# A change to a kernel

A Trainium2 kernel in raw Bass. Each change is traced through the code before it is run; then its result is given, and at the end why.

## The inputs

From the reference program:

~~~python
kernel_name = 'mk_adj_resnorm_d2_adj_r2_2d63a9'
~~~

The reference program's inputs, by name, type and shape:

~~~text
x: float32 [3327, 128]
adj: float32 [3327, 3327]
L0_gnn_W1: float32 [64, 128]
L0_gnn_W2: float32 [64, 64]
L0_gnn_W3: float32 [64, 128]
L0_gnn_U1: float32 [2, 128, 128]
L0_gnn_U2: float32 [2, 128, 128]
L0_gnn_ln_g: float32 [128]
L0_gnn_ln_b: float32 [128]
L1_gnn_gat_W: float32 [3, 128, 128]
L1_gnn_gat_a: float32 [3, 256, 1]
L1_gnn_edge_Wih: float32 [384, 128]
L1_gnn_edge_Whh: float32 [384, 128]
L1_gnn_edge_bih: float32 [384]
L1_gnn_edge_bhh: float32 [384]
L1_gnn_node_Wih: float32 [384, 128]
L1_gnn_node_Whh: float32 [384, 128]
L1_gnn_node_bih: float32 [384]
L1_gnn_node_bhh: float32 [384]
~~~

## The kernel

This version passes the check below. Parts that the changes do not touch are left out, as marked.

~~~python
import math
from contextlib import ExitStack
import concourse.bass as bass
from concourse import mybir
F32 = mybir.dt.float32
I32 = mybir.dt.int32
BF16 = mybir.dt.bfloat16
ALU = mybir.AluOpType
ACT = mybir.ActivationFunctionType
AX = mybir.AxisListType
P = 128
NEG = -9.0e15
# ... lines 13 to 25 left out
SORTED = 48
# ... lines 27 to 31 left out
    def sb(name, shape, dt=F32):
        return ctx.enter_context(nc.sbuf_tensor(name, shape, dt))
    def ps(name, shape, dt=F32):
        return ctx.enter_context(nc.psum_tensor(name, shape, dt))
    def sem(name):
        return ctx.enter_context(nc.semaphore(name))
# ... lines 38 to 55 left out
def segment_tops(eng, src, width, cand, seg, begun=0):
# ... lines 57 to 70 left out
class Search:
# ... lines 72 to 77 left out
        self.width = width
# ... lines 79 to 132 left out
    def begin(self, eng, tiles=2):
# ... lines 134 to 138 left out
        last, tau = self.sorted[:, :, SORTED - 1], self.sorted[:, :, SORTED]
# ... lines 140 to 165 left out
    def solve_halving(self, eng, cand, halvings, low_bits=LOW_BITS, first_step=FIRST_STEP):
# ... lines 167 to 170 left out
        width = cand[0].shape[1]
# ... lines 172 to 234 left out
    def end(self, eng, both_ways, tiles=2, spills=False):
# ... lines 236 to 283 left out
        eng.tensor_scalar(all_of("scale"), all_of(strict), 2.0 ** -24, 1.0 - 2.0 ** -24, ALU.mult, ALU.add)
# ... lines 285 to 364 left out
        eng.tensor_scalar(one("scale"), one("strict"), 2.0 ** -24, 1.0 - 2.0 ** -24, ALU.mult, ALU.add)
# ... lines 366 to 396 left out
        eng.match_replace(out=self.work[:, :], in_to_replace=self.hits[:, k, 8 * n:8 * n + 8], in_values=src,
                          imm_value=BIG_E)
    def drop_ties(self, eng, k):
        eng.match_replace(out=self.work[:, ::-1], in_to_replace=self.drops[:, k, :], in_values=self.work[:, ::-1],
                          imm_value=-1.0)
# ... lines 402 to 405 left out
    def select(self, eng, k, e_pad, kind, flag, regs, both_ways, found=False, late=None):
# ... lines 407 to 465 left out
def layer0(nc, d, dims, H, ident):
    N, NP, T = dims
    PAIRS = T // 2
    CH = 512
    SEGS = [-(-NP // g) for g in SEG]
    NC = -(-NP // CH)
# ... lines 472 to 479 left out
    with ExitStack() as ctx:
        sb, ps, sem = scope(nc, ctx)
# ... lines 482 to 485 left out
        adj = [sb(f"adj{i}", [P, NP]) for i in range(2)]
# ... lines 487 to 491 left out
        rowmax, negmax, total, kept = (
# ... lines 493 to 497 left out
        UT = sb("UT", [P, 2, 2, P])
        qs = [sb(f"qs{i}", [P, P]) for i in range(2)]
        gate, pool_gate = sb("gate", [P, 1]), sb("pool_gate", [P, 1])
# ... lines 501 to 506 left out
        tr = [ps(f"tr{i}", [P, CH]) for i in range(2)]
# ... lines 508 to 525 left out
        adj_loaded = [sem(f"l0_adj_loaded{i}") for i in range(2)]
# ... lines 527 to 534 left out
        tr_ready = sem("l0_tr_ready")
# ... lines 536 to 556 left out
        def seq(step, p, slot):
            return (p + step * PAIRS) * 2 + slot
        def over_pairs(eng, pair, tail=1):
# ... lines 560 to 580 left out
        def over_pairs_with_rows(eng, pair, ahead=1):
# ... lines 582 to 591 left out
        def chunk(step, p, slot, c):
            base = PROJ + step * T * NC
            if step == 0 and at(p, 0):
                base = FIRST_PROJ
            if step == 1 and at(p, 0):
                return base + (slot * WHOLE + c if c < WHOLE else 2 * WHOLE + slot)
            return base + (p * 2 + slot) * NC + c
        def bank(step, p, slot, c):
            return chunk(step, p if isinstance(p, int) else 2, slot, c) % 2
        with nc.Block() as block:
            @block.sync
            def _(eng):
                for h in half_of:
                    eng.dma_start(W3T[:, h], d["W3T"]).then_inc(xt_loaded, 16)
                eng.dma_start(XT[:, :], d["x_t"]).then_inc(xt_loaded, 16)
                eng.dma_start(W1T[:, :], d["W1T"]).then_inc(in_loaded, 16)
                for h in half_of:
                    eng.dma_start(W2T[:, h], d["W2T"]).then_inc(in_loaded, 16)
                eng.dma_start(XR[0][:, :, 0:P], d["x_rows"]).then_inc(rows_loaded, 16)
                eng.dma_start(H[:, :, :], d["x_rows"]).then_inc(rows_loaded, 16)
                eng.dma_start(UT[:, 0, :, :], d["U1T"]).then_inc(rows_loaded, 16)
                eng.dma_start(UT[:, 1, :, :], d["U2T"]).then_inc(rows_loaded, 16)
                for hop in range(2):
                    with eng.Fori(0, PAIRS) as q:
                        for k in range(2):
                            eng.wait_ge(adj_free, seq(hop, q, k) + 1)
                            eng.dma_start(adj[k][:, :], d["adjT"][bass.ds((q * 2 + k) * P, P), :]).then_inc(adj_loaded[k], 16)
                eng.wait_ge(addedA, 2 * PAIRS)
                eng.wait_ge(addedR, UNITS)
            @block.gpsimd
            def _(eng):
# ... lines 623 to 731 left out
            def _(eng):
# ... lines 733 to 735 left out
                for step in range(2):
# ... lines 737 to 760 left out
                    def logits(p, k):
                        for c in range(NC):
                            logit(p, k, c)
                    def rows_of(u, hop, k):
# ... lines 765 to 770 left out
                        for j in range(T):
                            mm = eng.matmul(accR[:, :], adj[k][:, j * P:(j + 1) * P], xf[:, j, :],
# ... lines 773 to 779 left out
                    def turn_rows(u, s):
                        eng.wait_ge(rowR_ready, u * 2 + 2)
                        for k in range(2):
                            mm = eng.transpose(xt[:, k, :], rawR[s][k][:, 0:P], ident[:, :])
                        mm.then_inc(xtR_ready, 1)
                    def update_rows(u, hop):
                        eng.wait_ge(xTR_ready, u + 1)
                        for k in range(2):
                            mm = eng.matmul(zp[:, k, :], xT[:, k, :], UT[:, 0, hop, :], start=True, stop=True)
                        mm.then_inc(zR_ready, 1)
                    def turn_flags(p):
                        eng.wait_ge(flags_ready, turn_of(step, p) + 1)
                        eng.wait_ge(rowA_ready, seq(step, p, 0) + 1)
                        for k in range(1 if at(p, PAIRS) else 2):
                            mm = eng.transpose(flagT[:, k, :], find.flags[:, k:k + 1], ident[:, :])
                        if step == 1 and not at(p, PAIRS):
                            eng.matmul(slots, ones, find.counts[:, 1, :], start=True, stop=False)
                            mm = eng.matmul(slots, upto, find.counts[:, 0, :], start=False, stop=True)
                        mm.then_inc(flagT_ready, 1)
# ... lines 799 to 805 left out
                    def take_rows(p):
                        eng.wait_ge(slots_ready, p + 1)
                        for k in range(2):
                            mm = eng.matmul(taken, hot[k],
                                            XR[1][:, bass.ds(p * 2 + k, 1), :].rearrange("p a n -> p (a n)"),
                                            start=False, stop=at(p, PAIRS - 1) and k == 1)
                        mm.then_inc(taken_ready, 1)
                    def project_taken():
# ... lines 814 to 816 left out
                        eng.transpose(xt[:, 0, :], taken_rows[:, 0:P], ident[:, :]).then_inc(taken_turned, 1)
# ... lines 818 to 821 left out
                    def update_taken():
                        eng.wait_ge(rowA_ready, seq(step, PAIRS, 0) + 2)
                        eng.transpose(xt[:, 0, :], rowA[0][:, :], ident[:, :]).then_inc(xtA_ready, 1)
                        eng.wait_ge(xTA_ready, turn_of(step, PAIRS) + 1)
                        eng.matmul(zp[:, 0, :], xT[:, 0, :], UT[:, 1, step, :], start=True, stop=True).then_inc(zA_ready, 1)
                    def place_taken():
                        eng.wait_ge(home_ready, 1)
                        eng.wait_ge(lg_free, 2 + chunk(step, PAIRS, 0, NC - 1) + 1)
                        eng.wait_ge(wT_ready, (seq(step, PAIRS, 0) + 1) * NC)
                        eng.wait_ge(zsA_ready, turn_of(step, PAIRS) + 2)
                        for c in range(NC):
                            if c >= 4:
                                eng.wait_ge(placed_read, c - 3)
                            for t in range(c * 4, min(c * 4 + 4, T)):
                                mm = eng.matmul(place_banks[c % 4][:, (t % 4) * P:(t % 4 + 1) * P],
                                                home[:, t * P:(t + 1) * P], zsA[:, 0, :], start=True, stop=True)
                            mm.then_inc(placed, 1)
                    def attend_part(p, b, k, c):
# ... lines 840 to 842 left out
                        if c < NC:
                            sl = cols(c)
                            for j in range(sl.start // P, sl.stop // P):
                                o = j * P - sl.start
                                mm = eng.transpose(tr[(k * NC + c) % 2][:, o:o + P],
                                                   e[b][k][:, j * P:(j + 1) * P], ident[:, :])
                            mm.then_inc(tr_ready, 1)
                        if c > 0:
# ... lines 851 to 854 left out
                            for j in range(sl.start // P, sl.stop // P):
                                o = j * P - sl.start
                                mm = eng.matmul(accA[:, :], wT[(k * NC + c - 1) % 2][:, o:o + P], xa[:, j, 0:P],
                                                start=(j == 0), stop=(j == T - 1))
                            if c == NC:
                                mm.then_inc(accA_ready, 1)
                                eng.drain()
                                eng.sem_inc(wT_free, 1)
                            else:
                                mm.then_inc(wT_free, 1)
# ... lines 865 to 867 left out
                    def turn_attended(p):
                        eng.wait_ge(rowA_ready, seq(step, p, 1) + 2)
                        eng.wait_ge(zsA_ready, turn_of(step, p) + 1)
                        for k in range(2):
                            mm = eng.transpose(xt[:, k, :], rowA[k][:, :], ident[:, :])
                        mm.then_inc(xtA_ready, 1)
                    def update(p):
                        eng.wait_ge(xTA_ready, turn_of(step, p) + 1)
                        for k in range(2):
                            mm = eng.matmul(zp[:, k, :], xT[:, k, :], UT[:, 1, step, :], start=True, stop=True)
                        if step == 1:
                            mm.then_inc(zA_ready, 1)
# ... lines 880 to 967 left out
                    if step == 0:
# ... lines 969 to 981 left out
                        for c in range(1, NC):
                            eng.wait_ge(lg_free, 2 + chunk(0, 0, 1, NC - 1) + c + 1)
# ... lines 984 to 1011 left out
            def _(eng):
# ... lines 1013 to 1016 left out
                for step in range(2):
# ... lines 1018 to 1022 left out
                    def copy_logit_of(st, p, b, k, c):
                        sl = cols(c, N)
                        eng.wait_ge(lg_ready, chunk(st, p, k, c) + 1)
# ... lines 1026 to 1047 left out
                    def exps(p, b, k):
                        eng.wait_ge(negmax_ready, seq(step, p, k) + 1)
# ... lines 1050 to 1062 left out
                    def copy_rows_of(u, s, hop, k):
# ... lines 1064 to 1068 left out
                        else:
                            eng.activation(rawR[s][k][:, 0:P], accR[:, 0:P], ACT.Copy,
                                           scale=inv_sums[:, bass.ds((u - PAIRS) * 2 + k, 1)])\
# ... lines 1072 to 1085 left out
                    def copy_weights(p, k, c):
                        n = seq(step, p, k) * NC + c
                        sl = cols(c)
                        eng.wait_ge(tr_ready, n + 1)
# ... lines 1090 to 1093 left out
                    def copy_row(p, b, k):
                        if k == 0:
                            eng.wait_ge(addedA, turn_of(step, p))
                        eng.wait_ge(accA_ready, seq(step, p, k) + 1)
# ... lines 1098 to 1139 left out
                    def copy_taken():
# ... lines 1141 to 1147 left out
                        eng.wait_ge(qs_free, seq(step, PAIRS, 0) + 1)
# ... lines 1149 to 1238 left out
            def _(eng):
                flag = eng.alloc_register("round_flag")
# ... lines 1241 to 1251 left out
                for step in range(2):
                    def tops(p, b, k, begun=0):
                        eng.wait_ge(lg_free, 2 + chunk(step, p, k, NC - 1) + 1)
# ... lines 1255 to 1259 left out
                        eng.tensor_scalar(negmax[k], rowmax[k], -1.0, None, ALU.mult).then_inc(negmax_ready, 1)
# ... lines 1261 to 1349 left out
                    def find_homes():
# ... lines 1351 to 1359 left out
                        eng.wait_ge(tr_ready, seq(step, PAIRS - 1, 0) * NC)
# ... lines 1361 to 1365 left out
                    def taken_batch():
                        eng.wait_ge(lg_free, 2 + chunk(step, PAIRS, 0, NC - 1) + 1)
# ... lines 1368 to 1372 left out
                        eng.tensor_scalar(negmax[0], rowmax[0], -1.0, None, ALU.mult).then_inc(negmax_ready, 1)
# ... lines 1374 to 1400 left out
                    else:
                        ready = WHOLE * CH
                        for k in range(2):
                            eng.wait_ge(lg_free, 2 + chunk(1, 0, k, WHOLE - 1) + 1)
# ... lines 1405 to 1414 left out
def normalize_and_sum(nc, d, dims, H, ident, diag, epm, negs, first_adj, first_adj_loaded):
    N, NP, T = dims
    HEADS = 3
    BUFS = 4
    HALF = T // 2
    NC = -(-T // 4)
    with ExitStack() as ctx:
        sb, ps, sem = scope(nc, ctx)
# ... lines 1423 to 1430 left out
        adj = [sb(f"g_adj{i}", [P, NP]) for i in range(BUFS)]
        pos = [sb(f"pos{i}", [P, NP], BF16) for i in range(2)]
        neg = [sb(f"neg{i}", [P, NP], BF16) for i in range(2)]
        dblock = [sb(f"dblock{i}", [P, P]) for i in range(2)]
        dsum = [sb(f"dsum{i}", [P, 1]) for i in range(2)]
        WT = sb("gat_WT_s", [P, HEADS, P])
# ... lines 1437 to 1453 left out
        adj_loaded = [sem(f"g_adj_loaded{i}") for i in range(BUFS)]
# ... lines 1455 to 1459 left out
        diag_ready, mask_ready = sem("g_diag_ready"), sem("g_mask_ready")
# ... lines 1461 to 1476 left out
        with nc.Block() as block:
            @block.sync
            def _(eng):
                eng.dma_start(X[:, :, :], d["x_rows"]).then_inc(x_loaded, 16)
                eng.dma_start(shift[:, :], d["ln_b"].partition_broadcast(P)).then_inc(x_loaded, 16)
                eng.dma_start(gain[:, :], d["ln_g"].partition_broadcast(P)).then_inc(x_loaded, 16)
                eng.dma_start(WT[:, :, :], d["gat_WT"]).then_inc(loaded, 16)
                eng.dma_start(av[:, :, :], d["gat_a"]).then_inc(loaded, 16)
                def load(r, q):
                    t = r * BUFS + q
                    eng.wait_ge(adj_free, t + 1)
                    eng.dma_start(adj[q][:, :], d["adjT"][bass.ds(t * P, P), :]).then_inc(adj_loaded[q], 16)
                over_tiles(eng, load)
                eng.dma_start(first_adj[:, :], d["adj"][0:P, :]).then_inc(first_adj_loaded, 16)
                eng.wait_ge(hT_ready, NC)
                eng.dma_start(d["hT"], hT[:, :]).then_inc(stored, 16)
                most = NP - 2 * P
                eng.wait_ge(sums_copied, T)
                eng.dma_start(d["nsT"][:, 0:most], nsT[:, 0:most]).then_inc(stored, 16)
                eng.wait_ge(sums_copied, T + 2)
                eng.dma_start(d["nsT"][:, most:NP], nsT[:, most:NP]).then_inc(stored, 16)
                eng.wait_ge(stored, 48)
            @block.gpsimd
            def _(eng):
                eng.wait_ge(x_loaded, 48)
                for i in range(2):
                    eng.tensor_tensor(X[:, half(i), :], X[:, half(i), :],
                                      shift[:, :].unsqueeze(1).to_broadcast([P, HALF, P]), ALU.add)
                    eng.drain()
                    eng.sem_inc(x_shifted, 1)
            @block.tensor
            def _(eng):
# ... lines 1509 to 1511 left out
                for h in range(HEADS):
                    mm = eng.matmul(vp[:, h, :], WT[:, h, :], av[:, h, :], start=True, stop=True)
                mm.then_inc(v_summed, 1)
                for c in range(NC):
# ... lines 1516 to 1518 left out
                    for j in tiles_of(group(c)):
                        mm = eng.transpose(tp[c % 2][:, (j % 4) * P:(j % 4 + 1) * P], H[:, j, :], ident[:, :])
                    mm.then_inc(hT_turned, 1)
                def support(r, q):
# ... lines 1523 to 1525 left out
                    for j in range(T):
                        mm = eng.matmul(sp[k][:, :], H[:, j, :], adj[q][:, j * P:(j + 1) * P],
                                        start=(j == 0), stop=(j == T - 1))
                def project():
                    eng.wait_ge(hT_ready, NC)
                    eng.wait_ge(v_ready, 1)
                    for j in range(T):
                        mm = eng.matmul(yp[:, j, :], hT[:, j * P:(j + 1) * P],
                                        V[:, :, :].rearrange("p a b -> p (a b)"), start=True, stop=True)
                    mm.then_inc(y_summed, 1)
                def tile(r, q):
                    t, k = r * BUFS + q, q % 2
                    first = isinstance(r, int) and t == 0
# ... lines 1539 to 1543 left out
                    eng.wait_ge(mask_ready, t + 1)
# ... lines 1545 to 1554 left out
            def _(eng):
                eng.sem_inc(sums_copied, 2)
                def squares(n, i):
                    eng.wait_ge(mean_ready, 2 * n + i + 1)
                    for t in tiles_of(half(i)):
                        eng.activation(sq[:, t, :], H[:, t, :], ACT.Square, bias=negmean[:, t:t + 1],
                                       accum_out=var[:, t:t + 1])
                    eng.drain()
                    eng.sem_inc(squared, 1)
                def root(n, i):
                    eng.wait_ge(var_ready, 2 * n + i + 1)
                    eng.activation(var[:, half(i)], var[:, half(i)], ACT.Sqrt).then_inc(std_ready, 1)
                squares(0, 0)
                root(0, 0)
                squares(0, 1)
                root(0, 1)
                squares(1, 0)
                root(1, 0)
                squares(1, 1)
                root(1, 1)
                for c in range(NC):
                    n = min(512, NP - c * 512)
                    eng.wait_ge(hT_turned, c + 1)
                    eng.activation(hT[:, c * 512:c * 512 + n], tp[c % 2][:, 0:n], ACT.Copy).then_inc(hT_ready, 1)
                def copy_sums(r, q):
                    t, k = r * BUFS + q, q % 2
                    eng.wait_ge(sums_ready, t + 1)
                    eng.activation(nsT[:, bass.ds(t * P, P)], sp[k][:, :], ACT.Copy)
                    eng.activation(raw[:, bass.ds(t, 1), :], ep[k][:, :].unsqueeze(1), ACT.Copy)
                    eng.drain()
                    eng.sem_inc(sums_copied, 1)
                over_tiles(eng, copy_sums)
            @block.vector
            def _(eng):
# ... lines 1589 to 1599 left out
                def clear_diagonal(r, q):
                    t, k = r * BUFS + q, q % 2
                    eng.wait_ge(adj_loaded[q], (r + 1) * 16)
                    block_ = adj[q][:, bass.ds(t * P, P)]
                    eng.tensor_tensor(dblock[k][:, :], block_, ident[:, :], ALU.mult)
                    eng.drain()
                    eng.tensor_tensor(block_, block_, dblock[k][:, :], ALU.subtract)
                    eng.tensor_reduce(dsum[k][:, :], dblock[k][:, :], AX.X, ALU.add)
                    eng.drain()
                    eng.sem_inc(diag_ready, 1)
                    eng.tensor_copy(diag[:, bass.ds(t, 1)], dsum[k][:, :])
                def masks(r, q):
                    t, k = r * BUFS + q, q % 2
                    eng.wait_ge(mask_free, t + 1)
                    eng.tensor_scalar(pos[k][:, :], adj[q][:, :], 0.0, None, ALU.is_gt)
                    eng.tensor_scalar(neg[k][:, :], adj[q][:, :], 0.0, 0.0, ALU.is_lt, ALU.add,
                                      accum_out=negs[:, bass.ds(t, 1)])
                    eng.drain()
                    eng.sem_inc(mask_ready, 1)
# ... lines 1619 to 1638 left out
                clear_diagonal(0, 0)
# ... lines 1640 to 1646 left out
                masks(0, 0)
# ... lines 1648 to 1652 left out
                eng.tensor_tensor(y1[:, :, :], y0[:, :, :], Y[:, :, 0, :], ALU.subtract)
# ... lines 1654 to 1656 left out
                eng.tensor_tensor(y0[:, :, :], y1[:, :, :], Y[:, :, 1, :], ALU.subtract)
                eng.drain()
                eng.tensor_copy(Y[:, :, 2, :], y0[:, :, :]).then_inc(y_ready, 1)
                def tile(r, q):
                    if isinstance(r, int) and r == 0 and q == 0:
                        return
                    clear_diagonal(r, q)
                    masks(r, q)
# ... lines 1665 to 1670 left out
                eng.scalar_tensor_tensor(epm[:, :, :], esum[:, :, :], 0.2, esum[:, :, :], ALU.mult, ALU.max)
def gates_and_output(ctx, nc, d, dims, H, ident, diag, room, probs, banks, gs_stored, sup_copied):
    N, NP, T = dims
    CH = 512
    NC = -(-NP // CH)
    UNITS = 2 * NC
    sem = scope(nc, ctx)[2]
    free = [room[:, room.shape[1] - 1, :]] + probs
    used = [0] * len(free)
    def sb(n, name, shape):
        first, used[n] = used[n], used[n] + math.prod(shape[1:])
        part = free[n][:, first:used[n]]
        return part if len(shape) == 2 else part.rearrange("p (a b) -> p a b", b=shape[2])
    hT = room[:, 0, :]
    support = [room[:, 1 + g, :] for g in range(2)]
    OT = room[:, 3, :]
# ... lines 1687 to 1700 left out
    weights = sem("o_weights")
# ... lines 1702 to 1710 left out
    def width(c):
        return min(CH, NP - c * CH)
    def cols(c):
        return slice(c * CH, c * CH + width(c))
# ... lines 1715 to 1718 left out
    def early_loads(eng):
        for g, name in enumerate(("edge", "node")):
            eng.dma_start(Wi[g][:, :], d[f"{name}_WihT"]).then_inc(weights, 16)
            eng.dma_start(Wh[g][:, :], d[f"{name}_WhhT"]).then_inc(weights, 16)
            eng.dma_start(b_in[g][:, :], d[f"{name}_bihT"]).then_inc(weights, 16)
            eng.dma_start(b_h[g][:, :], d[f"{name}_bhhT"]).then_inc(weights, 16)
# ... lines 1725 to 1746 left out
    def products(eng):
        eng.wait_ge(weights, 16 * 8)
        for u in range(UNITS):
            c, g, i = u // 2, u % 2, u % 2
            rp, zp, inp, hnp = (t[:, 0:width(c)] for t in sums[i])
# ... lines 1752 to 1766 left out
        for c in range(NC):
# ... lines 1768 to 1774 left out
            for t in tiles(c):
                mm = eng.transpose(rows_bank(c)[:, (t % 4) * P:(t % 4 + 1) * P], OT[:, t * P:(t + 1) * P],
                                   ident[:, :])
            mm.then_inc(turned, 1)
    def gates(eng):
        eng.wait_ge(biases_ready, 1)
        for u in range(UNITS):
            c, g, i = u // 2, u % 2, u % 2
            n = width(c)
            rp, zp, inp, hnp = sums[i]
            eng.wait_ge(r_summed, u + 1)
            eng.activation(r[i][:, 0:n], rp[:, 0:n], ACT.Sigmoid, bias=b_rz[g][:, 0:1]).then_inc(r_ready, 1)
# ... lines 1787 to 1789 left out
            eng.activation(z[i][:, 0:n], zp[:, 0:n], ACT.Sigmoid, bias=b_rz[g][:, 1:2]).then_inc(z_ready, 1)
            eng.wait_ge(arg_ready, u + 1)
            eng.activation(s[i][:, 0:n], arg[i][:, 0:n], ACT.Sigmoid, scale=2.0, bias=b_new[g][:, :])\
               .then_inc(s_ready, 1)
        for c in range(NC):
            eng.wait_ge(mean_ready, c + 1)
            for t in tiles(c):
                eng.activation(sq[:, t, :], H[:, t, :], ACT.Square, bias=negmean[:, t:t + 1],
# ... lines 1798 to 1802 left out
    def blends(eng):
        eng.wait_ge(weights, 16 * 8)
# ... lines 1805 to 1809 left out
        def candidate(u):
            c, g, i = u // 2, u % 2, u % 2
            n = width(c)
# ... lines 1813 to 1819 left out
        def blend(u):
            c, g, i = u // 2, u % 2, u % 2
            n = width(c)
# ... lines 1823 to 1864 left out
def attention_and_gates(nc, d, dims, H, ident, diag, epm, negs, first_adj, first_adj_loaded):
    N, NP, T = dims
    HEADS = 3
    PAIRS = T // 2
    NC = -(-NP // 512)
    PER_PAIR = 2 * HEADS * NC
    BANKS = 6
    RING = 6
    LEAD = BANKS - 1
    order = [(k, h) for k in range(2) for h in range(HEADS)]
    with ExitStack() as ctx:
        sb, ps, sem = scope(nc, ctx)
# ... lines 1877 to 1883 stand in the diff
        dblock = sb("a_dblock", [P, P])
        mx = [sb(f"a_mx{i}", [P, 1]) for i in range(HEADS)]
        gate = sb("a_gate", [P, 1])
        negmax = [sb(f"a_negmax{i}", [P, 1]) for i in range(HEADS)]
        den = [sb(f"a_den{i}", [P, 1]) for i in range(HEADS)]
        inv = [sb(f"a_inv{i}", [P, 1]) for i in range(HEADS)]
        rows = sb("a_rows", [P, P])
        rowsT = sb("a_rowsT", [P, HEADS, P])
        gs = [sb(f"a_gs{i}", [P, P]) for i in range(2)]
        w = {"flags": sb("a_flags", [P, 32]), "flags_t": sb("a_flags_t", [P, 32]),
             "flag_max": sb("a_flag_max", [P, 1]), "flag_int": sb("a_flag_int", [P, 1], I32)}
# ... lines 1895 to 1900 stand in the diff
        eb_turned = sem("a_eb_turned")
        eb_copied = [sem(f"a_eb_copied{i}") for i in range(2)]
        logit_ready = sem("a_logit_ready")
        exp_ready = sem("a_exp_ready")
        inv_ready = sem("a_inv_ready")
        tr_ready = sem("a_tr_ready")
        pT_ready = sem("a_pT_ready")
        pT_free = sem("a_pT_free")
        acc_ready = sem("a_acc_ready")
        rows_ready = sem("a_rows_ready")
        rt_ready = sem("a_rt_ready")
        rowsT_ready = sem("a_rowsT_ready")
# ... lines 1913 to 1918 stand in the diff
        EB_BANKS = 4
        by_engine = [-(-EB_GROUPS // 2), EB_GROUPS // 2]
        def width(c):
            return min(512, NP - c * 512)
        def blocks(c):
            return range(4 * c, min(4 * c + 4, T))
        def seq(p, n):
# ... lines 1926 to 1931 stand in the diff
                pair(p, False, False)
            pair(PAIRS - 1, False, True)
        with nc.Block() as block:
            @block.sync
            def _(eng):
                for k in range(2):
                    eng.sem_inc(gs_stored[k], 16)
                eng.dma_start(W[:, :, :], d["gat_W"]).then_inc(loaded, 16)
                eng.dma_start(adj[1][:, :], d["adj"][P:2 * P, :]).then_inc(adj_loaded[1], 16)
                for c in range(NC):
                    sl = slice(c * 512, c * 512 + width(c))
                    eng.dma_start(adjT[:, sl], d["adjT"][0:P, sl]).then_inc(adjT_loaded[c], 16)
                def store(p, k):
                    t = p * 2 + k
                    eng.wait_ge(sup_copied, t + 1)
                    eng.dma_start(d["gsT"][:, bass.ds(t * P, P)], gs[k][:, :]).then_inc(gs_stored[k], 16)
                def after(p, k, more_rows, more_turned):
                    if more_rows:
                        eng.wait_ge(logit_ready, seq(p, k * HEADS + HEADS - 1) + 1)
                        eng.dma_start(adj[k][:, :], d["adj"][bass.ds((p * 2 + k + 2) * P, P), :])\
                           .then_inc(adj_loaded[k], 16)
                    if more_turned:
                        for c in range(NC):
                            sl = slice(c * 512, c * 512 + width(c))
                            eng.wait_ge(pT_ready, chunk(p, (k * HEADS + HEADS - 1) * NC + c) + 1)
                            eng.dma_start(adjT[:, sl], d["adjT"][bass.ds((p * 2 + k + 1) * P, P), sl])\
                               .then_inc(adjT_loaded[c], 16)
                after(0, 0, True, True)
                store(0, 0)
                after(0, 1, True, True)
                with eng.Fori(1, PAIRS - 1) as p:
                    store(p - 1, 1)
                    after(p, 0, True, True)
                    store(p, 0)
                    after(p, 1, True, True)
                store(PAIRS - 2, 1)
                after(PAIRS - 1, 0, False, True)
                eng.wait_ge(logit_ready, seq(PAIRS, 0))
                early_loads(eng)
                store(PAIRS - 1, 0)
                store(PAIRS - 1, 1)
                late_load_and_stores(eng)
            @block.tensor
            def _(eng):
                for g in range(EB_GROUPS):
# ... lines 1977 to 1979 left out
                    for j in blocks(c):
                        mm = eng.transpose(tr[g % EB_BANKS][:, (j % 4) * P:(j % 4 + 1) * P],
                                           epm[:, j, h:h + 1].to_broadcast([P, P]), ident[:, :])
                    mm.then_inc(eb_turned, 1)
                for i in range(2):
                    eng.wait_ge(eb_copied[i], by_engine[i])
                eng.wait_ge(loaded, 16)
                def turn(p, g, first, last_read):
                    if g >= PER_PAIR:
                        p, g = p + 1, g - PER_PAIR
                    n, c = g // NC, g % NC
                    if c == 0:
# ... lines 1992 to 2003 stand in the diff
                    if order[n][1] == 0:
                        eng.wait_ge(sup_copied, p * 2 + order[n][0])
                    eng.wait_ge(rowsT_ready, q)
                    eng.transpose(rt, rows[:, :], ident[:, :]).then_inc(rt_ready, 1)
                def project(p, n):
                    k, h = order[n]
                    if h == HEADS - 1:
                        t = p * 2 + k
                        eng.wait_ge(rowsT_ready, seq(p, n) + 1)
                        eng.wait_ge(sup_copied, t)
                        for g in range(HEADS):
                            mm = eng.matmul(sup, W[:, g, :], rowsT[:, g, :],
                                            start=(g == 0), stop=(g == HEADS - 1))
                        mm.then_inc(sup_ready, 1)
                def pair(p, first, last):
# ... lines 2019 to 2025 stand in the diff
                        if before is not None and c == NC - 1:
                            project(*before)
                        eng.wait_ge(pT_ready, chunk(p, g) + 1)
                        if c == 0 and before is not None:
                            eng.wait_ge(rows_ready, seq(p, n))
                        for j in blocks(c):
                            mm = eng.matmul(acc[:, :], pT[g % RING][:, (j % 4) * P:(j % 4 + 1) * P],
                                            H[:, j, :], start=(j == 0), stop=(j == T - 1))
                        mm.then_inc(acc_ready if c == NC - 1 else pT_free, 1)
                for g in range(LEAD):
                    turn(0, g, True, False)
                over_pairs(eng, pair)
                turn_rows(PAIRS - 1, len(order) - 1)
                project(PAIRS - 1, len(order) - 1)
                products(eng)
            @block.scalar
            def _(eng):
                for g in range(0, EB_GROUPS, 2):
                    h, c = g // NC, g % NC
                    eng.wait_ge(eb_turned, g + 1)
                    eng.activation(EB[:, h, c * 512:c * 512 + width(c)], tr[g % EB_BANKS][:, 0:width(c)], ACT.Copy)\
                       .then_inc(eb_copied[0], 1)
                def exp(p, n):
                    if n >= len(order):
                        p, n = p + 1, n - len(order)
                    h = order[n][1]
                    eng.wait_ge(logit_ready, seq(p, n) + 1)
                    eng.activation(prob[h][:, :], prob[h][:, :], ACT.Exp, bias=negmax[h][:, :],
# ... lines 2054 to 2059 stand in the diff
                    eng.activation(rows[:, :], acc[:, :], ACT.Copy, scale=inv[order[n][1]][:, :])\
                       .then_inc(rows_ready, 1)
                def copy_turned(p, n):
                    k, h = order[n]
                    t = p * 2 + k
                    eng.wait_ge(rt_ready, seq(p, n) + 1)
                    if h == 0:
                        eng.wait_ge(sup_ready, t)
                    eng.activation(rowsT[:, h, :], rt, ACT.Copy).then_inc(rowsT_ready, 1)
                    if h == HEADS - 1:
                        eng.wait_ge(sup_ready, t + 1)
                        eng.wait_ge(gs_stored[k], 16 * (p + 1))
                        eng.activation(gs[k][:, :], sup, ACT.Copy, scale=1.0 / HEADS)
                        eng.drain()
                        eng.sem_inc(sup_copied, 1)
                def pair(p, first, last):
                    for n in range(len(order)):
# ... lines 2077 to 2082 stand in the diff
                            copy_turned(*before)
                exp(0, 0)
                exp(0, 1)
                over_pairs(eng, pair)
# ... lines 2087 to 2092 stand in the diff
                regs = [eng.alloc_register(f"neg_group{q}") for q in range(4)]
                eng.memset(w["flags"][:, :], 0.0)
                eng.drain()
                eng.tensor_reduce(w["flags"][:, 0:1], negs[:, :], AX.X, ALU.max)
                spread_flags(eng, [w])
                load_flag(eng, w, flag, regs)
                for g in range(1, EB_GROUPS, 2):
                    h, c = g // NC, g % NC
                    eng.wait_ge(eb_turned, g + 1)
                    eng.tensor_copy(EB[:, h, c * 512:c * 512 + width(c)], tr[g % EB_BANKS][:, 0:width(c)])\
                       .then_inc(eb_copied[1], 1)
                eng.drain()
                eng.wait_ge(eb_copied[0], by_engine[0])
                def spread_minus():
                    quarters = [slice(q, q + 32) for q in range(0, P, 32)]
                    for h in range(HEADS):
                        with eng.Fori(0, T) as t:
                            eng.tensor_copy(dblock[:, 0:32], epm[:, bass.ds(t, 1), HEADS + h].to_broadcast([P, 32]))
                            eng.drain()
                            eng.transpose(dblock[:, 32:64], dblock[:, 0:32])
                            eng.drain()
                            for n, own in enumerate(quarters):
# ... lines 2115 to 2141 stand in the diff
                        eng.wait_ge(tr_ready, (seq(p, n) - 2) * NC)
                    eng.memset(gate[:, :], 0.0)
                    eng.tensor_tensor_reduce(prob[h][:, :], adj[k][:, :], EB[:, h, :], 1.0, -3.0e38,
# ... lines 2145 to 2160 stand in the diff
                        if not (first and g < RING):
                            eng.wait_ge(pT_free, chunk(p, g) - RING + 1)
                        eng.tensor_tensor(pT[g % RING][:, 0:width(c)], tr[g % BANKS][:, 0:width(c)],
                                          adjT[:, c * 512:c * 512 + width(c)], ALU.mult).then_inc(pT_ready, 1)
                def inverse(p, n):
                    eng.wait_ge(exp_ready, seq(p, n) + 1)
                    if not (isinstance(p, int) and p == 0 and n < HEADS):
                        eng.wait_ge(rows_ready, seq(p, n) - HEADS + 1)
                    eng.reciprocal(inv[order[n][1]][:, :], den[order[n][1]][:, :]).then_inc(inv_ready, 1)
# ... lines 2170 to 2180 stand in the diff
    N, NP, T = dims
    with ExitStack() as ctx:
        sb, ps, sem = scope(nc, ctx)
        H = sb("H", [P, T, P])
        ident = sb("ident", [P, P])
        layer0(nc, d, dims, H, ident)
        diag = sb("diag", [P, T])
        epm = sb("epm", [P, T, 6])
        negs = sb("negs", [P, T])
        first_adj, first_adj_loaded = sb("first_adj", [P, NP]), sem("first_adj_loaded")
        normalize_and_sum(nc, d, dims, H, ident, diag, epm, negs, first_adj, first_adj_loaded)
        attention_and_gates(nc, d, dims, H, ident, diag, epm, negs, first_adj, first_adj_loaded)
def kernel(x, adj, L0_gnn_W1, L0_gnn_W2, L0_gnn_W3, L0_gnn_U1, L0_gnn_U2, L0_gnn_ln_g, L0_gnn_ln_b,
# ... lines 2194 to 2200 left out
    T = -(-N // P)
    T += T % 2
    NP = T * P
    rows = np.concatenate([x] + [x[-1:]] * (NP - N), axis=0)
    adj_rows = np.zeros((NP, NP), adj.dtype)
    adj_rows[:N, :N] = adj
    arrays = {
        "x_rows": rows,
        "x_t": c(rows.T),
        "adj": adj_rows,
        "adjT": c(adj_rows.reshape(T, P, T, P).transpose(0, 3, 2, 1)).reshape(NP, NP),
# ... lines 2212 to 2226 left out
    d["hT"] = nc.dram_tensor("hT_scratch", (P, NP), F32, kind="Internal").ap()
# ... lines 2228 to 2232 left out
~~~

## The check

Each version is built for the chip and then run in the instruction-level simulator with its race detector on. The run must end, and the outputs must be finite and agree with the reference within bounds. A version can fail by a data race, a semaphore race, a deadlock, NaN or inf, wrong values, a read of memory that it has not written, or a refusal by the build. The simulator fills memory that was never written with NaN and refuses most reads of bytes that still belong to an earlier tile.

## Change 1, to the kernel above

~~~diff
--- before.py
+++ after.py
@@ -1877,7 +1877,13 @@
         EB = sb("EB", [P, 2 * HEADS, NP])
         adj = [first_adj, sb("a_adj1", [P, NP])]
         adjT = sb("a_adjT", [P, NP])
-        negmask = sb("negmask", [P, NP], mybir.dt.uint8)
+        negmask = [sb(f"negmask{k}", [P, NP], mybir.dt.uint8) for k in range(2)]
+        straight = [sb(f"a_straight{i}", [P, 512]) for i in range(2)]
+        straight_minus = [sb(f"a_straight_minus{i}", [P, 512]) for i in range(2)]
+        mask_gate = sb("a_mask_gate", [P, 1])
+        is_own = sb("a_is_own", [P, T + 3])
+        own_part = sb("a_own_part", [P, 4, P])
+        straight_mask = sb("a_straight_mask", [P, 512], mybir.dt.uint8)
         prob = [sb(f"prob{i}", [P, NP]) for i in range(HEADS)]
         pT = [sb(f"pT{i}", [P, 512]) for i in range(RING)]
         W = sb("gat_W_s", [P, HEADS, P])
@@ -1895,6 +1901,8 @@
         tr = [ps(f"a_tr{i}", [P, 512]) for i in range(BANKS)]
         acc_bank, small_bank = ps("a_acc", [P, 512]), ps("a_small", [P, 512])
         acc, rt, sup = acc_bank[:, 0:P], small_bank[:, 0:P], small_bank[:, P:2 * P]
+        def negmax_of_row(n):
+            return tr[(n * NC + STRAIGHT) % BANKS][:, 0:P]
         loaded = sem("a_loaded")
         adj_loaded = [first_adj_loaded, sem("a_adj_loaded1")]
         adjT_loaded = [sem(f"a_adjT_loaded{c}") for c in range(NC)]
@@ -1913,6 +1921,9 @@
         sup_ready = sem("a_sup_ready")
         sup_copied = sem("a_sup_copied")
         gs_stored = [sem(f"a_gs_stored{i}") for i in range(2)]
+        diagonal_cleared = sem("a_diagonal_cleared")
+        raw_read, mask_ready = sem("a_raw_read"), sem("a_mask_ready")
+        negmax_spread, straight_ready = sem("a_negmax_spread"), sem("a_straight_ready")
         early_loads, late_load_and_stores, products, gates, blends = gates_and_output(
             ctx, nc, d, dims, H, ident, diag, EB, [t[:, :] for t in prob], tr + [acc_bank, small_bank], gs_stored, sup_copied)
         EB_GROUPS = HEADS * NC
@@ -1926,6 +1937,8 @@
             return p * 2 * HEADS + n
         def chunk(p, g):
             return p * PER_PAIR + g
+        STRAIGHT = LEAD
+        assert len(blocks(STRAIGHT)) == 4
         def over_pairs(eng, pair):
             pair(0, True, False)
             with eng.Fori(1, PAIRS - 1) as p:
@@ -1992,12 +2005,17 @@
                         eng.wait_ge(exp_ready, seq(p, n) + 1)
                     if not (first and g < BANKS):
                         eng.wait_ge(pT_ready, chunk(p, g) - BANKS + 1)
+                    if c == STRAIGHT:
+                        eng.wait_ge(logit_ready, seq(p, n) + 1)
+                        eng.transpose(negmax_of_row(n), negmax[order[n][1]][:, 0:1].to_broadcast([P, P]), ident[:, :])\
+                           .then_inc(negmax_spread, 1)
+                        return
                     for j in blocks(c):
                         mm = eng.transpose(tr[g % BANKS][:, (j % 4) * P:(j % 4 + 1) * P],
                                            prob[order[n][1]][:, j * P:(j + 1) * P], ident[:, :])
                         if last_read and j == 4 * c and len(blocks(c)) > 1:
                             mm.then_inc(pT_free, 1)
-                    mm.then_inc(tr_ready, 1)
+                    mm.then_inc(tr_ready, 2 if c == STRAIGHT - 1 else 1)
                 def turn_rows(p, n):
                     q = seq(p, n)
                     eng.wait_ge(rows_ready, q + 1)
@@ -2019,7 +2037,7 @@
                     for g in range(PER_PAIR):
                         n, c = g // NC, g % NC
                         if g + LEAD < PER_PAIR or not last:
-                            turn(p, g + LEAD, first and g + LEAD < PER_PAIR, c == 0 and not (first and g == 0))
+                            turn(p, g + LEAD, first and g + LEAD < PER_PAIR, c == 1 and not (first and g == 1))
                         before = None if first and n == 0 else (p, n - 1) if n else (p - 1, len(order) - 1)
                         if before is not None and c == 3:
                             turn_rows(*before)
@@ -2054,6 +2072,18 @@
                                    accum_out=den[h][:, :])
                     eng.drain()
                     eng.sem_inc(exp_ready, 1)
+                def exp_straight(p, n):
+                    h = order[n][1]
+                    q = seq(p, n)
+                    eng.wait_ge(negmax_spread, q + 1)
+                    if not (isinstance(q, int) and q < 2):
+                        eng.wait_ge(pT_ready, (q - 1) * NC)
+                    for to, e in ((straight, h), (straight_minus, HEADS + h)):
+                        for j in blocks(STRAIGHT):
+                            eng.activation(to[n % 2][:, (j % 4) * P:(j % 4 + 1) * P], negmax_of_row(n), ACT.Exp,
+                                           bias=epm[:, j, e:e + 1])
+                    eng.drain()
+                    eng.sem_inc(straight_ready, 1)
                 def copy_rows(p, n):
                     eng.wait_ge(acc_ready, seq(p, n) + 1)
                     eng.wait_ge(inv_ready, seq(p, n) + 1)
@@ -2077,6 +2107,7 @@
                         before = None if first and n == 0 else (p, n - 1) if n else (p - 1, len(order) - 1)
                         if before is not None:
                             copy_rows(*before)
+                        exp_straight(p, n)
                         if n + 2 < len(order) or not last:
                             exp(p, n + 2)
                         if before is not None:
@@ -2087,6 +2118,40 @@
                 copy_rows(PAIRS - 1, len(order) - 1)
                 copy_turned(PAIRS - 1, len(order) - 1)
                 gates(eng)
+            @block.gpsimd
+            def _(eng):
+                def masks(p, k):
+                    eng.wait_ge(raw_read, p * 2 + k)
+                    eng.tensor_tensor(mask_gate[:, :], ident[:, 0:1], ident[:, 0:1], ALU.add)
+                    eng.tensor_scalar(adj[k][:, :], adj[k][:, :], 0.0, NEG, ALU.is_le, ALU.mult)
+                    eng.drain()
+                    eng.sem_inc(mask_ready, 1)
+                def clear_diagonal(p, k):
+                    t = p * 2 + k
+                    eng.wait_ge(adjT_loaded[STRAIGHT], (t + 1) * 16)
+                    eng.tensor_tensor(mask_gate[:, :], ident[:, 0:1], ident[:, 0:1], ALU.add)
+                    own_block = is_own[:, bass.ds(T - 1 - t, 4)].unsqueeze(2).to_broadcast([P, 4, P])
+                    eng.tensor_tensor(own_part[:, :, :], ident[:, :].unsqueeze(1).to_broadcast([P, 4, P]), own_block,
+                                      ALU.mult)
+                    eng.drain()
+                    eng.tensor_tensor(own_part[:, :, :], own_columns, own_part[:, :, :], ALU.mult)
+                    eng.drain()
+                    eng.tensor_tensor(own_columns, own_columns, own_part[:, :, :], ALU.subtract)
+                    eng.drain()
+                    eng.sem_inc(diagonal_cleared, 1)
+                own_columns = adjT[:, STRAIGHT * 512:STRAIGHT * 512 + 512].rearrange("p (a n) -> p a n", a=4)
+                eng.memset(is_own[:, :], 0.0)
+                eng.drain()
+                eng.memset(is_own[:, T - 1 - 4 * STRAIGHT:T - 4 * STRAIGHT], 1.0)
+                eng.drain()
+                clear_diagonal(0, 0)
+                masks(0, 1)
+                clear_diagonal(0, 1)
+                with eng.Fori(1, PAIRS) as p:
+                    masks(p, 0)
+                    clear_diagonal(p, 0)
+                    masks(p, 1)
+                    clear_diagonal(p, 1)
             @block.vector
             def _(eng):
                 flag = eng.alloc_register("negative_flag")
@@ -2115,27 +2180,31 @@
                                 for to in quarters:
                                     eng.tensor_copy(EB[to, HEADS + h, bass.ds(t * P + 32 * n, 32)], dblock[own, 32:64])
                             eng.drain()
+                def read_raw(p, k):
+                    block_ = adj[k][:, bass.ds((p * 2 + k) * P, P)]
+                    eng.tensor_tensor(dblock[:, :], block_, ident[:, :], ALU.mult)
+                    eng.drain()
+                    eng.tensor_tensor(block_, block_, dblock[:, :], ALU.subtract)
+                    eng.drain()
+                    eng.tensor_scalar(negmask[k][:, :], adj[k][:, :], 0.0, None, ALU.is_lt)
+                    eng.drain()
                 def masks(p, k):
-                    eng.wait_ge(adj_loaded[k], (p + 1) * 16)
+                    block_ = adj[k][:, bass.ds((p * 2 + k) * P, P)]
+                    if isinstance(p, int) and p == 0 and k == 0:
+                        eng.tensor_scalar(adj[k][:, :], adj[k][:, :], 0.0, NEG, ALU.is_le, ALU.mult)
+                        eng.drain()
+                    else:
+                        eng.wait_ge(mask_ready, p * 2 + k)
                     eng.memset(gate[:, :], 0.0)
-                    block_ = adj[k][:, bass.ds((p * 2 + k) * P, P)]
-                    with eng.If(eng.snap(flag) > 0):
-                        if isinstance(p, int) and p == 0 and k == 0:
-                            spread_minus()
-                        eng.tensor_tensor(dblock[:, :], block_, ident[:, :], ALU.mult)
-                        eng.drain()
-                        eng.tensor_tensor(block_, block_, dblock[:, :], ALU.subtract)
-                        eng.drain()
-                        eng.tensor_scalar(negmask[:, :], adj[k][:, :], 0.0, None, ALU.is_lt)
-                        eng.drain()
-                    eng.tensor_scalar(adj[k][:, :], adj[k][:, :], 0.0, NEG, ALU.is_le, ALU.mult)
-                    eng.drain()
                     eng.scalar_tensor_tensor(block_, ident[:, :], NEG, block_, ALU.mult, ALU.min)
                     eng.drain()
-                def logits(p, n, early):
+                def logits(p, n, early, more):
                     if n >= len(order):
                         p, n = p + 1, n - len(order)
                     k, h = order[n]
+                    following = ((p, 1) if k == 0 else (p + 1, 0)) if h == 1 and more else None
+                    if following is not None:
+                        eng.wait_ge(adj_loaded[following[1]], (following[0] + 1) * 16)
                     if h == 0:
                         masks(p, k)
                     if not early:
@@ -2145,16 +2214,42 @@
                                              ALU.add, ALU.max, mx[h][:, :])
                     eng.drain()
                     with eng.If(eng.snap(flag) > 0):
-                        eng.copy_predicated(prob[h][:, :], negmask[:, :], EB[:, HEADS + h, :])
+                        eng.copy_predicated(prob[h][:, :], negmask[k][:, :], EB[:, HEADS + h, :])
                         eng.drain()
                         eng.tensor_reduce(mx[h][:, :], prob[h][:, :], AX.X, ALU.max)
                         eng.drain()
+                        if following is not None:
+                            read_raw(*following)
+                    if following is not None:
+                        eng.sem_inc(raw_read, 1)
                     eng.tensor_scalar(negmax[h][:, :], mx[h][:, :], -1.0, None, ALU.mult)\
                        .then_inc(logit_ready, 1)
+                def weigh_straight(p, n, ring_free, c):
+                    k, h = order[n]
+                    g = n * NC + c
+                    values = straight[n % 2][:, 0:width(c)]
+                    weights = adjT[:, c * 512:c * 512 + width(c)]
+                    eng.wait_ge(straight_ready, seq(p, n) + 1)
+                    if h == 0:
+                        eng.wait_ge(diagonal_cleared, p * 2 + k + 1)
+                    if not ring_free:
+                        eng.wait_ge(pT_free, chunk(p, g) - RING + 1)
+                    eng.memset(gate[:, :], 0.0)
+                    with eng.If(eng.snap(flag) > 0):
+                        eng.tensor_scalar(straight_mask[:, 0:width(c)], weights, 0.0, None, ALU.is_lt)
+                        eng.drain()
+                        eng.copy_predicated(values, straight_mask[:, 0:width(c)],
+                                            straight_minus[n % 2][:, 0:width(c)])
+                        eng.drain()
+                    eng.scalar_tensor_tensor(pT[g % RING][:, 0:width(c)], values, 1.0, weights, ALU.min, ALU.mult)\
+                       .then_inc(pT_ready, 1)
                 def weigh(p, n, first):
                     k, h = order[n]
                     for c in range(NC):
                         g = n * NC + c
+                        if c == STRAIGHT:
+                            weigh_straight(p, n, first and g < RING, c)
+                            continue
                         eng.wait_ge(tr_ready, chunk(p, g) + 1)
                         if h == 0:
                             eng.wait_ge(adjT_loaded[c], (p * 2 + k + 1) * 16)
@@ -2170,11 +2265,16 @@
                 def pair(p, first, last):
                     for n in range(len(order)):
                         if n + 2 < len(order) or not last:
-                            logits(p, n + 2, first and n == 0)
+                            logits(p, n + 2, first and n == 0, not (last and n >= HEADS - 1))
                         inverse(p, n)
                         weigh(p, n, first)
-                logits(0, 0, True)
-                logits(0, 1, True)
+                eng.wait_ge(adj_loaded[0], 16)
+                eng.memset(gate[:, :], 0.0)
+                with eng.If(eng.snap(flag) > 0):
+                    spread_minus()
+                    read_raw(0, 0)
+                logits(0, 0, True, True)
+                logits(0, 1, True, True)
                 over_pairs(eng, pair)
                 blends(eng)
 def program(nc, d, dims):
~~~

### Trace

1. The hunks in order:
   - SBUF: two `negmask`, `straight`, `straight_minus`, `mask_gate`, `is_own`, `own_part`, `straight_mask`.
   - `negmax_of_row`, a view of a `tr` bank.
   - Five semaphores: `diagonal_cleared`, `raw_read`, `mask_ready`, `negmax_spread`, `straight_ready`.
   - `STRAIGHT = LEAD` = 5, with an assert.
   - PE: chunk 5 becomes one transpose of a broadcast `negmax`; `tr_ready` rises by 2 at chunk 4; the `pT_free` make-up moves from c == 0 to c == 1.
   - Scalar: `exp_straight`.
   - A gpsimd stream with `masks` and `clear_diagonal`.
   - Vector: `read_raw`, shorter `masks`, `following` in `logits`, `weigh_straight`, a new prologue.

2. Shape and space. The assert needs T >= 24. T = 24, NC = 6, NP = 3072 is used for hand runs. New bytes per partition: 3072 (second mask) + 4096 + 4096 + 4 + 108 + 2048 + 512, about 14 KB. The visible buffers (EB 73728, prob 36864, four NP rows of 12288, H 12288, pT 12288 and small ones) come to about 196 KB in all, against about 213 KB usable. It fits. A different T is not checked here.

3. Values. The transpose gives `out[j, r] = negmax[r]`. Scalar adds the bias `epm[:, j, e]`, so `straight` holds exp(e[col] - max[row]), already in the transposed layout. Positive and negative weights select `straight` and `straight_minus`; zero weights multiply to 0. Does an unmasked column overflow? A padded row has only masked logits, so negmax is 9e15 and Exp gives inf. `scalar_tensor_tensor(..., values, 1.0, weights, ALU.min, ALU.mult)` makes it 1, times 0. No NaN forms, and legitimate values are at most about 1. The inf lives only in `straight`. If padding exists, a checker that objects to any intermediate inf would object here; the stated check asks for finite outputs. This stays a residual risk. `den` still comes from the full `prob` row.

4. Diagonal. `is_own` is 1 at T-21. The window starts at T-1-t, so the hit is a = t-20: t = 20..23 give a = 0..3, others none. Bounds: t = 0 ends at T+3, t = T-1 starts at 0. Each dependent gpsimd op is separated by a drain, and every core works on its own partitions.

5. `adjT` chunk 5. Gpsimd waits `adjT_loaded[5] >= (t+1)*16`, clears, and increments `diagonal_cleared`; vector waits `p*2+k+1` at h == 0. The next load waits for `pT_ready` of the h = 2 chunk 5, after the vector reads. Closed for t = 0, a middle t and T-1.

6. `raw_read`. `logits(0,1)` makes it 1, for gpsimd `masks(0,1)`. `logits(0,4)` makes 2, for (1,0). Row 7, called in pair 0 at n = 5, makes 3, for (1,1). In the last pair n = 2 has `more` False, and (PAIRS-1,1) was already released one pair earlier. `mask_ready` counts 1, 2, 3 match `p*2+k`. `adj_loaded` is waited on by vector before its increment, so gpsimd sees landed bytes.

7. Does the earlier `adj_loaded` wait deadlock? Vector in pair p, n = 2, waits for adj[0] of p+1. Sync first passes `store(p-1,1)`, needing `sup_copied` 2p, which PE and scalar reach within row 0 of pair p, whose chunks are weighed. It then needs `logit_ready` of row 2, made at n = 0. At n = 5, adj[1] needs `store(p,0)`, from row 2's projection during row 3. Both can proceed. Gpsimd `masks(p,1)` stands behind `clear_diagonal(p,0)`, whose load needs row 5 of p-1 weighed; vector wants that mask at n = 1 of p. `masks(1,0)` stands behind `clear_diagonal(0,1)`, which needs row 2; vector wants it at n = 4. Closed.

8. `negmask[k]` is written at h = 1 of the other k, after its own last use. `read_raw` drains `dblock` between operations.

9. `pT_free`. Matmuls 0..4 give 5, matmul 5 goes to `acc_ready`, matmul 6 gives 6, the turn at g = 7 gives 7, matmul 7 gives 8. Chunk 11 needs 6: matmul 6 is after matmul 5, and the Trainium skill states that matmuls complete in program order. Chunk 12 needs 7, raised by its own transpose, after matmul 6. In the last pair g = 31 makes no turn, so row 4's make-up is lost; does chunk 35 starve? It needs 30 within the pair: 29 by matmul 28, and matmul 30 gives 30, needing chunk 30 weighed and `rows_ready` of row 4. It closes. Chunk 34 needs 29.

10. `tr_ready`. Chunk 4 raises it to 6(n+1), so later chunk counts agree. Row q's logits wait for (q-2)*6: all five prob transposes of row q-3 are done and chunk 5 is no longer read. `negmax[h]` is read by the spread of row q-3, which may follow that count; but vector already ran `weigh(q-3)`, which waited on `straight_ready` and through it `negmax_spread`. Closed. Whether an increment of 2 on a transpose is accepted is unseen; the Trainium skill describes compute increments of 1, while the passing code uses `sem_inc(..., 2)`.

11. PSUM bank 5. The chunk at 6n+5 waits for `pT_ready >= 6n`, so row n-1's straight chunk was weighed and scalar's reads of bank 5 were drained. Transposes go to other banks meanwhile. `straight[n % 2]` is rewritten after `pT_ready >= (q-1)*6`, which covers row q-2.

12. Liveness between PE, scalar and vector. At g = 6n PE needs row n's logits and row n-1's weights. Scalar then gets `negmax_spread`, having first done `copy_rows` of the previous row, the `rows_ready` PE needs. `exp(n+2)` needs logits made in vector iteration n before the weights. For row 0, PE's g = 0 turn skips the bank wait and scalar has finished exps 0 and 1. No cycle.

13. Neighbours. `gate` is memset in `weigh_straight` and again in the next `logits`, with no drain when the flag is 0: write after write on one strict FIFO engine, never read. The measured hazard in the Trainium skill is a read after a write, so this is a small doubt. The prologue waits `adj_loaded[0] >= 16` before `spread_minus` and `read_raw(0, 0)`, and vector alone masks (0,0).

14. Weighing: no certain fault was found. The riskiest new access is the reuse of `negmax` and tr[5] by the spread, closed by `eng.wait_ge(straight_ready, seq(p, n) + 1)`. Remaining doubts are the intermediate inf, the increment of 2 and the `gate` rewrite. The forecast is a pass.

Verdict before the run: it passes the check (chance of passing: 75 in 100).

### Result

The version produced NaN or inf.

~~~text
NonfiniteError: dt.float32@a_tr5_set:[[512, 128], [1, 128]]_acted has 1207 nonfinite elements, 7.366943359375%
~~~

## Trying a fix

Step 3 found it: the Exp in `exp_straight`, reading `a_tr5`, overflows before `ALU.min` or weights act. The 1207 nonfinite elements are 7.3669 percent of 128 by 128, not whole rows of 128, so likely masked columns overflow too. The exponent must be capped at zero before Exp.

~~~diff
--- before.py
+++ after.py
@@ -1881,4 +1881,5 @@
         straight = [sb(f"a_straight{i}", [P, 512]) for i in range(2)]
         straight_minus = [sb(f"a_straight_minus{i}", [P, 512]) for i in range(2)]
+        minus_epm = sb("a_minus_epm", [P, T, 2 * HEADS])
         mask_gate = sb("a_mask_gate", [P, 1])
         is_own = sb("a_is_own", [P, T + 3])
@@ -2081,6 +2082,9 @@
                     for to, e in ((straight, h), (straight_minus, HEADS + h)):
                         for j in blocks(STRAIGHT):
-                            eng.activation(to[n % 2][:, (j % 4) * P:(j % 4 + 1) * P], negmax_of_row(n), ACT.Exp,
-                                           bias=epm[:, j, e:e + 1])
+                            eng.activation(to[n % 2][:, (j % 4) * P:(j % 4 + 1) * P], negmax_of_row(n), ACT.Relu,
+                                           scale=-1.0, bias=minus_epm[:, j, e:e + 1])
+                    eng.drain()
+                    for to in (straight, straight_minus):
+                        eng.activation(to[n % 2][:, :], to[n % 2][:, :], ACT.Exp, scale=-1.0)
                     eng.drain()
                     eng.sem_inc(straight_ready, 1)
@@ -2113,4 +2117,6 @@
                         if before is not None:
                             copy_turned(*before)
+                eng.activation(minus_epm[:, :, :], epm[:, :, :], ACT.Copy, scale=-1.0)
+                eng.drain()
                 exp(0, 0)
                 exp(0, 1)
~~~

Relu gives max(0, max[row] - e[col]), so Exp with scale -1.0 stays between 0 and 1, even for a fully masked row. Unmasked values keep their exponent. The drain separates the Relu writes from the in-place Exp, and `straight_ready` still follows both. `minus_epm` adds 576 bytes at T = 24. The remaining risks are a second fault behind the first, such as a race in the new streams, and the unseen Relu use. A pass is more likely than not. Chance of passing: 77 in 100.

The patched version failed with a data race.

~~~text
RaceCondition: Single-core race (core 0)
WRITE(a_gate) without proper synchronization with prior op WRITE(a_gate) which is DVE instruction #4871, but this WRITE is only synchronized with DVE instructions through #4866.
Prior Instruction I-22393 : DVE Memset wait:S[a_diagonal_cleared]>=1 out=[dt.float32@a_gate_set:[[1, 128], [1, 1]]] mode=Const constant=0 
Current Instruction I-22410 : DVE Memset wait:S[a_mask_ready]>=1 out=[dt.float32@a_gate_set:[[1, 128], [1, 1]]] mode=Const constant=0 
~~~

### A second try, on top of the first

The nonfinite report is gone, and a second fault that it hid now shows: step 13 took it for a small doubt. The prior Memset of `a_gate` waits for `a_diagonal_cleared` >= 1, so it is that of `weigh_straight(0, 0)`. The current one waits for `a_mask_ready` >= 1, so it is that of `masks(0, 1)`, called by `logits(0, 3)` at n = 1. The only drains after the prior write are inside the `If` on `flag`, likely not taken here, so nothing confirms instruction #4871 before the rewrite. The change set this off by its new `gate` memset. A drain straight after it is needed. It also covers the last pair, where rows 4 and 5 are weighed with no `logits` and its drains between them. The prologue and `mask_gate` writes are already followed by drains.

~~~diff
--- before.py
+++ after.py
@@ -2242,4 +2242,5 @@
                         eng.wait_ge(pT_free, chunk(p, g) - RING + 1)
                     eng.memset(gate[:, :], 0.0)
+                    eng.drain()
                     with eng.If(eng.snap(flag) > 0):
                         eng.tensor_scalar(straight_mask[:, 0:width(c)], weights, 0.0, None, ALU.is_lt)
~~~

The unconditional drain completes each `gate` write of `weigh_straight` whatever `flag` holds, so the following memset is ordered, in later pairs and at the end too. It adds no semaphore count and no space, and waits for no other engine, so it brings no deadlock. The first fault did not return. What remains is a third fault further on, in the gpsimd stream, the `pT_free` counts or the reuse of `negmax`; the hand counts there closed. Chance of passing: 77 in 100.

The patched version passed the check.

The run confirms both repairs together, though not on a chip. Relu bounds both exponentials. The drain removes the reported race on `gate` but adds more order than needed: it waits for all earlier Vector work, while only the previous `gate` write had to finish, and both writes store 0.0. No printed line reads `gate`, so the drain changes no result and only quiets the check. The change's design is kept.

## Why change 1 failed

The row maximum comes from `prob`, where `adj` has pushed columns without an edge down by `NEG`, while `exp_straight` adds the bare `epm` term with no mask. Such a column can exceed the maximum by more than fp32 exp can hold (about 88.7). In a row with no edge, `negmax` is about 9e15 and a block's 128 values all overflow. Before the change, every exponential was taken of `prob` less its own maximum, so none exceeded 1.

The second fault has its own rule: the race detector wants the earlier Vector write to a tile confirmed, by a drain or a semaphore, before the same engine rewrites it; queue order alone did not satisfy it. Before the change, each `gate` memset was followed by a drain before the next.

On a chip (not run), an oversized value would be clamped to 1 and multiplied by a zero weight by the printed code, so probably only the checker objects.

The trace in hindsight. Step 3 went wrong in its weighing. It found the inf for a padded row, then wrote "legitimate values are at most about 1" and "The inf lives only in `straight`". The second of these is false: the same Exp with the `HEADS + h` bias puts the inf into `straight_minus` too. It named only edgeless rows as a source of overflow, and it leaned on "the stated check asks for finite outputs" to leave an intermediate inf as a residual risk. The check as printed also lists "NaN or inf" as a failure of its own. Asking what bounds the argument for a column without an edge would have raised this to the leading fault.

Step 13 saw the `gate` rewrite with no drain when the flag is 0 and called it a small doubt, because the queue is in order and the tile is never read. That argues about the stored value. The check fails a version for a data race whatever the value, and the second run did so.

Step 2 also counted "four NP rows of 12288" beside H; the printed fp32 rows besides EB and prob are three, `first_adj`, `a_adj1` and `adjT`. The conclusion that it fits stands.

Of step 14's other doubts, the `tr_ready` increment of 2 is unchanged in the patched version, which passed.

To carry over. When exponentials are recomputed from unmasked terms against a maximum taken over masked ones, bound the exponent for the masked-out elements too. A clamp applied after Exp does not keep the intermediate finite for a checker that inspects each activation's result. For this race detector, a scratch tile that the Vector engine only writes still needs its last write confirmed before the next one, on every path, including the one that skips an `If`.
